# A change to a kernel

A Trainium2 kernel in Tile for eight cores. Each change is traced through the code before it is run; then its result is given, and at the end why.

## The inputs

From the reference program:

~~~python
kernel_name = 'mk_prb_d1_jaxref_r4_4ffff2'
~~~

The reference program's inputs, by name, type and shape, before any split over the cores:

~~~text
L0_attn_x: bfloat16 [16, 512, 256]
L0_attn_log_lambda: bfloat16 [64]
L0_attn_B_w: bfloat16 [64, 256]
L0_attn_C_w: bfloat16 [256, 64]
L0_attn_D_skip: bfloat16 [256]
L0_attn_ssm_norm_w: bfloat16 [256]
L0_attn_ffn_norm_w: bfloat16 [256]
L0_attn_w1: bfloat16 [688, 256]
L0_attn_w2: bfloat16 [256, 688]
L0_attn_w3: bfloat16 [688, 256]
L0_ffn_gate_w: bfloat16 [32, 256]
L0_ffn_gate_bias: bfloat16 [32]
L0_ffn_w_gate: bfloat16 [32, 128, 256]
L0_ffn_w_up: bfloat16 [32, 128, 256]
L0_ffn_w_down: bfloat16 [32, 256, 128]
L0_ffn_sh_gate: bfloat16 [256, 256]
L0_ffn_sh_up: bfloat16 [256, 256]
L0_ffn_sh_down: bfloat16 [256, 256]
~~~

## The kernel

This version passes the check below.

~~~python
import contextlib
import concourse.bass as bass
from concourse import mybir
from concourse.masks import make_identity
BF = mybir.dt.bfloat16
F32 = mybir.dt.float32
ALU = mybir.AluOpType
ACT = mybir.ActivationFunctionType
AX = mybir.AxisListType
P = 128
D = 256
NE = 32
FF = 688
NJ = 8
BLOCKS = [(0, 4), (4, 3), (7, 1)]
CORES = ("core_a", "core_b", "hbm")
GROUP = [list(range(8))]
def input_shard_spec():
    return {"L0_attn_x": (CORES, None, None)}
def kernel(tc, ins, outs):
    nc = tc.nc
    v, s, g, pe, sp = nc.vector, nc.scalar, nc.gpsimd, nc.tensor, nc.sync
    i = {k.replace("L0_", ""): a[tuple([slice(None)] * len(a.shape))] for k, a in ins.items()}
    out = outs[0][:, :, :].flatten_outer_dims()
    x = i["attn_x"].flatten_outer_dims()
    with contextlib.ExitStack() as st:
        const = st.enter_context(tc.sbuf_pool(name="const", bufs=1))
        wp = st.enter_context(tc.sbuf_pool(name="weights", bufs=1))
        act = st.enter_context(tc.sbuf_pool(name="act", bufs=1))
        tmp = st.enter_context(tc.sbuf_pool(name="tmp", bufs=3))
        work = st.enter_context(tc.sbuf_pool(name="work", bufs=4))
        apool = st.enter_context(tc.sbuf_pool(name="apool", bufs=12))
        cbp = st.enter_context(tc.sbuf_pool(name="cbp", bufs=9))
        dram = st.enter_context(tc.tile_pool(name="dram", bufs=1, space=bass.MemoryType.DRAM))
        pacc = st.enter_context(tc.psum_pool(name="pacc", bufs=1))
        pgu = st.enter_context(tc.psum_pool(name="pgu", bufs=4))
        psm = st.enter_context(tc.psum_pool(name="psm", bufs=2))
        x_sb = act.tile([P, NJ, D], BF, name="x_sb")
        xv = x.rearrange("(j p) d -> p j d", p=P)
        s.dma_start(out=x_sb[:, 0:2, :], in_=xv[:, 0:2, :])
        s.dma_start(out=x_sb[:, 2:4, :], in_=xv[:, 2:4, :])
        shg = wp.tile([P, 2, 256], BF, name="shg")
        shu = wp.tile([P, 2, 256], BF, name="shu")
        shd = wp.tile([P, 2, 256], BF, name="shd")
        gT = wp.tile([P, 2, NE], BF, name="gT")
        xT = act.tile([P, 2, 1024], BF, name="xT")
        BwT = wp.tile([P, 2, 64], BF, name="BwT")
        sp.dma_start_transpose(out=xT[:, :, 0:512], in_=x[0:512, :])
        sp.dma_start_transpose(out=gT[:], in_=i["ffn_gate_w"])
        sp.dma_start_transpose(out=shg[:], in_=i["ffn_sh_gate"])
        sp.dma_start_transpose(out=shu[:], in_=i["ffn_sh_up"])
        s.dma_start(out=x_sb[:, 4:8, :], in_=xv[:, 4:8, :])
        ident = const.tile([P, P], BF, name="ident")
        make_identity(nc, ident[:])
        ones = const.tile([P, 512], BF, name="ones")
        v.memset(ones[:], 1.0)
        mhalf = const.tile([P, 4], F32, name="mhalf")
        v.memset(mhalf[:], -0.5)
        warm = const.tile([P, 1], F32, name="warm")
        s.activation(out=warm[:], in_=ones[:, 0:1], func=ACT.Silu)
        lam = const.tile([64, 1], BF, name="lam")
        bias = const.tile([P, NE], BF, name="bias")
        s.dma_start(out=bias[:], in_=i["ffn_gate_bias"].rearrange("(o e) -> o e", o=1).to_broadcast([P, NE]))
        ssw = const.tile([P, 2], BF, name="ssw")
        ffw = const.tile([P, 2], BF, name="ffw")
        dsk = const.tile([P, D], BF, name="dsk")
        ssb = const.tile([P, D], BF, name="ssb")
        Cw = wp.tile([P, 2, 64], BF, name="Cw")
        w2r = wp.tile([P, 2, 48], BF, name="w2r")
        s.dma_start(out=lam[:], in_=i["attn_log_lambda"].rearrange("(n o) -> n o", o=1))
        s.dma_start(out=ssw[:], in_=i["attn_ssm_norm_w"].rearrange("(c p) -> p c", p=P))
        g.dma_start(out=dsk[:], in_=i["attn_D_skip"].rearrange("(o e) -> o e", o=1).to_broadcast([P, D]))
        g.dma_start(out=ssb[:], in_=i["attn_ssm_norm_w"].rearrange("(o e) -> o e", o=1).to_broadcast([P, D]))
        g.dma_start(out=Cw[:], in_=i["attn_C_w"].rearrange("(c p) n -> p c n", p=P))
        g.dma_start(out=ffw[:], in_=i["attn_ffn_norm_w"].rearrange("(c p) -> p c", p=P))
        g.dma_start(out=w2r[:], in_=i["attn_w2"].rearrange("(c p) f -> p c f", p=P)[:, :, 640:688])
        FP = 6 * P
        w1T = wp.tile([P, 2, FP], BF, name="w1T")
        w3T = wp.tile([P, 2, FP], BF, name="w3T")
        w2T = wp.tile([P, 6, D], BF, name="w2T")
        wgv = i["ffn_w_gate"].rearrange("e i h -> (e i) h")
        wuv = i["ffn_w_up"].rearrange("e i h -> (e i) h")
        wdv = i["ffn_w_down"].rearrange("e h i -> (e h) i")
        NW = 8
        EW = NE // NW
        wg, wu, wd = [], [], []
        for k in range(NW):
            a = wp.tile([P, 2, EW * P], BF, name=f"wg{k}")
            sp.dma_start_transpose(out=a[:], in_=wgv[k * EW * P:(k + 1) * EW * P, :])
            b = wp.tile([P, 2, EW * P], BF, name=f"wu{k}")
            sp.dma_start_transpose(out=b[:], in_=wuv[k * EW * P:(k + 1) * EW * P, :])
            if k == 0:
                sp.dma_start_transpose(out=shd[:], in_=i["ffn_sh_down"])
            c = wp.tile([P, 1, EW * D], BF, name=f"wd{k}")
            sp.dma_start_transpose(out=c[:], in_=wdv[k * EW * D:(k + 1) * EW * D, :])
            wg.append(a)
            wu.append(b)
            wd.append(c)
            if k == 1:
                sp.dma_start_transpose(out=xT[:, :, 512:1024], in_=x[512:1024, :])
                sp.dma_start_transpose(out=BwT[:], in_=i["attn_B_w"])
        sp.dma_start_transpose(out=w1T[:, :, 0:FF], in_=i["attn_w1"])
        sp.dma_start_transpose(out=w3T[:, :, 0:FF], in_=i["attn_w3"])
        sp.dma_start_transpose(out=w2T[:, 0:5, :], in_=i["attn_w2"][:, 0:640])
        wps = psm.tile([P, 512], F32, name="wps", tag="sm")
        for k in range(8):
            pe.matmul(wps[:], lhsT=ones[:, 0:P], rhs=ones[:], start=True, stop=True)
        mv = const.tile([P, NJ, 2], F32, name="mv")
        rstd = const.tile([P, NJ], F32, name="rstd")
        ve = const.tile([P, NJ], F32, name="ve")
        xn = act.tile([P, NJ, D], BF, name="xn")
        xnT = act.tile([P, 2, 1024], BF, name="xnT")
        def ln(j0, n):
            for j in range(j0, j0 + n):
                bs = tmp.tile([P, 6], F32, name="bs")
                v.bn_stats(out=bs[:], in_=x_sb[:, j, :])
                v.bn_aggr(out=mv[:, j, :], in_=bs[:])
            js = slice(j0, j0 + n)
            v.tensor_scalar_add(ve[:, js], mv[:, js, 1], 1e-5)
            g.tensor_tensor(out=rstd[:, js], in0=ve[:, js], in1=mhalf[:, 0:n], op=ALU.pow)
            for j in range(j0, j0 + n):
                v.tensor_scalar(out=xn[:, j, :], in0=x_sb[:, j, :], scalar1=mv[:, j, 0:1], scalar2=rstd[:, j:j + 1],
                                op0=ALU.subtract, op1=ALU.mult)
        def transposed(dst, src, j0, n, scale=None):
            pt = psm.tile([P, 2, n, P], BF, name="pt", tag="sm")
            for k in range(n):
                for c in range(2):
                    pe.transpose(pt[:, c, k, :], src[:, j0 + k, c * P:(c + 1) * P], ident[:])
            for c in range(2):
                d = dst[:, c, j0 * P:(j0 + n) * P]
                sv = pt[:, c, :, :].rearrange("p a b -> p (a b)")
                if scale is not None:
                    s.activation(out=d, in_=sv, func=ACT.Copy, scale=scale[:, c:c + 1])
                elif c == 0 or j0 >= 4:
                    s.copy(out=d, in_=sv)
                else:
                    v.tensor_copy(d, sv)
        ln(0, 2)
        ln(2, 2)
        wsum = const.tile([P, NE], F32, name="wsum")
        bias5 = const.tile([P, NE], F32, name="bias5")
        v.tensor_scalar_add(bias5[:], bias[:], 0.5)
        cd = [dram.tile([NE, 512], BF, name=f"cd{h}") for h in range(2)]
        BIG = 1e30
        sh3 = [P, 4, NE]
        def b3(a, n):
            return a.unsqueeze(2).to_broadcast([P, 4, n])
        def e3(a):
            return a.unsqueeze(1).to_broadcast(sh3)
        def route_steps(h):
            js = slice(4 * h, 4 * h + 4)
            R = {}
            def t(name, shape, dt=F32):
                R[name] = act.tile(shape, dt, name=f"{name}{h}", tag=f"r_{name}")
                return R[name]
            def s0():
                if h == 0:
                    ws = psm.tile([P, NE], F32, name="ws", tag="sm")
                    for c in range(2):
                        pe.matmul(ws[:], lhsT=ones[:, 0:P], rhs=gT[:, c, :], start=(c == 0), stop=(c == 1))
                    v.tensor_copy(wsum[:], ws[:])
                lg = psm.tile(sh3, F32, name="lg", tag="sm")
                for k in range(4):
                    j = 4 * h + k
                    for c in range(2):
                        pe.matmul(lg[:, k, :], lhsT=xT[:, c, j * P:(j + 1) * P], rhs=gT[:, c, :], start=(c == 0), stop=(c == 1))
                R["lg"] = lg
            def s1():
                lg = R["lg"]
                mw = t("mw", sh3)
                g.tensor_tensor(out=mw[:], in0=e3(wsum[:]), in1=b3(mv[:, js, 0], NE), op=ALU.mult)
                v.tensor_tensor(out=mw[:], in0=lg[:], in1=mw[:], op=ALU.subtract)
                v.tensor_tensor(out=mw[:], in0=mw[:], in1=b3(rstd[:, js], NE), op=ALU.mult)
                th = t("th", sh3)
                s.activation(out=th[:], in_=mw[:], func=ACT.Tanh, scale=0.5)
                scores = t("scores", sh3)
                g.tensor_scalar(out=scores[:], in0=th[:], scalar1=0.5, scalar2=0.5, op0=ALU.mult, op1=ALU.add)
                sc = t("sc", sh3)
                v.scalar_tensor_tensor(out=sc[:], in0=th[:], scalar=0.5, in1=e3(bias5[:]), op0=ALU.mult, op1=ALU.add)
            def s2():
                scp = R["sc"][:].rearrange("p j (g a b) -> p (j g) a b", a=2, b=2)
                hi = t("hi", [P, 32, 2])
                pr = t("pr", [P, 32, 2])
                v.tensor_tensor(out=hi[:], in0=scp[:, :, :, 0], in1=scp[:, :, :, 1], op=ALU.max)
                v.tensor_tensor(out=pr[:], in0=scp[:, :, :, 0], in1=scp[:, :, :, 1], op=ALU.add)
                gs = t("gs", [P, 32])
                g2 = t("g2", [P, 32])
                v.tensor_tensor(out=gs[:], in0=hi[:, :, 0], in1=hi[:, :, 1], op=ALU.add)
                v.tensor_tensor(out=g2[:], in0=pr[:, :, 0], in1=pr[:, :, 1], op=ALU.max)
                v.tensor_tensor(out=gs[:], in0=gs[:], in1=g2[:], op=ALU.max)
                gm = t("gm", [P, 32])
                gtop = t("gtop", [P, 4, 8])
                for k in range(4):
                    v.max(out=gtop[:, k, :], in_=gs[:, k * 8:(k + 1) * 8])
                v.memset(gtop[:, :, 4:8], -BIG)
                for k in range(4):
                    v.match_replace(out=gm[:, k * 8:(k + 1) * 8], in_to_replace=gtop[:, k, :], in_values=gs[:, k * 8:(k + 1) * 8],
                                    imm_value=BIG)
            def s3():
                msk = t("msk", sh3)
                v.scalar_tensor_tensor(out=msk[:].rearrange("p j (g a) -> p (j g) a", a=4),
                                       in0=R["gm"][:].unsqueeze(2).to_broadcast([P, 32, 4]), scalar=BIG,
                                       in1=R["sc"][:].rearrange("p j (g a) -> p (j g) a", a=4), op0=ALU.is_equal, op1=ALU.mult)
                top = t("top", [P, 4, 8])
                mr = t("mr", sh3)
                for k in range(4):
                    v.max(out=top[:, k, :], in_=msk[:, k, :])
                for k in range(4):
                    v.match_replace(out=mr[:, k, :], in_to_replace=top[:, k, :], in_values=msk[:, k, :], imm_value=BIG)
            def s4():
                cw = t("cw", sh3)
                v.scalar_tensor_tensor(out=cw[:], in0=R["mr"][:], scalar=BIG, in1=R["scores"][:], op0=ALU.is_equal, op1=ALU.mult)
                den = t("den", [P, 4])
                v.reduce_sum(out=den[:], in_=cw[:], axis=AX.X)
                v.tensor_scalar_add(den[:], den[:], 1e-20)
                v.reciprocal(den[:], den[:])
                comb = t("comb", sh3, BF)
                v.scalar_tensor_tensor(out=comb[:], in0=cw[:], scalar=2.5, in1=b3(den[:], NE), op0=ALU.mult, op1=ALU.mult)
                cps = psm.tile([NE, 512], BF, name="cps", tag="sm")
                for k in range(4):
                    pe.transpose(cps[:, k * P:(k + 1) * P], comb[:, k, :], ident[:])
                cT = t("cT", [NE, 512], BF)
                s.copy(out=cT[:], in_=cps[:])
                if h == 0:
                    for e4 in range(2):
                        tt = cbp.tile([P, 4, 512], BF, name="cb", tag="cb")
                        cbs[0, e4] = tt[:]
                        for k in range(4):
                            src = cT[e4 * 4 + k:e4 * 4 + k + 1, :]
                            g.dma_start(out=tt[:, k, :], in_=src.unsqueeze(1).to_broadcast([1, P, 512]))
                        if e4 == 0:
                            g.dma_start(out=cd[h][:], in_=cT[:])
                else:
                    g.dma_start(out=cd[h][:], in_=cT[:])
            return [s0, s1, s2, s3, s4]
        def load_cb(b, e4, eng):
            j0, nj = BLOCKS[b]
            T = nj * P
            t = cbp.tile([P, 2048], BF, name="cb", tag="cb")
            tv = t[:, 0:4 * T].rearrange("p (e t) -> p e t", e=4)
            h, jj = divmod(j0, 4)
            src = cd[h][e4 * 4:(e4 + 1) * 4, jj * P:jj * P + T]
            ins_ = eng.dma_start(out=tv, in_=src.unsqueeze(0).to_broadcast([P, 4, T]))
            return tv, ins_
        CwT = wp.tile([64, D], BF, name="CwT")
        dsw = const.tile([P, D], BF, name="dsw")
        lamf = const.tile([64, 1], F32, name="lamf")
        ffwf = const.tile([P, 2], F32, name="ffwf")
        v2 = const.tile([P, NJ], F32, name="v2")
        r2 = const.tile([P, NJ], F32, name="r2")
        ms = const.tile([P, NJ], F32, name="ms")
        r3 = const.tile([P, NJ], F32, name="r3")
        x2 = act.tile([P, NJ, D], F32, name="x2")
        xd = act.tile([P, 4, D], F32, name="xd")
        z = act.tile([P, NJ, D], BF, name="z")
        zT = act.tile([P, 2, 1024], BF, name="zT")
        hsT = {}
        def ssm_setup():
            s.activation(out=lamf[:], in_=lam[:], func=ACT.Tanh, scale=0.5)
            v.tensor_scalar(out=lamf[:], in0=lamf[:], scalar1=0.5, scalar2=0.5, op0=ALU.mult, op1=ALU.add)
            for c in range(2):
                v.tensor_scalar_mul(BwT[:, c, :], BwT[:, c, :], ssw[:, c:c + 1])
            g.tensor_tensor(out=dsw[:], in0=dsk[:], in1=ssb[:], op=ALU.mult)
            v.tensor_copy(ffwf[:], ffw[:])
            ctp = psm.tile([64, D], BF, name="ctp", tag="sm")
            for c in range(2):
                pe.transpose(ctp[:, c * P:(c + 1) * P], Cw[:, c, :], ident[:])
            s.copy(out=CwT[:], in_=ctp[:])
        def w2_tail():
            g.memset(w1T[:, :, FF:FP], 0.0)
            g.memset(w3T[:, :, FF:FP], 0.0)
            g.memset(w2T[:, 5, :], 0.0)
            w2p = psm.tile([48, D], BF, name="w2p", tag="sm")
            for c in range(2):
                pe.transpose(w2p[:, c * P:(c + 1) * P], w2r[:, c, :], ident[:])
            s.copy(out=w2T[0:48, 5, :], in_=w2p[:])
        def r2_step(h):
            js = slice(4 * h, 4 * h + 4)
            g.tensor_tensor(out=v2[:, js], in0=rstd[:, js], in1=rstd[:, js], op=ALU.mult)
            g.tensor_tensor(out=v2[:, js], in0=v2[:, js], in1=mv[:, js, 1], op=ALU.mult)
            g.tensor_scalar(out=v2[:, js], in0=v2[:, js], scalar1=1e-6, scalar2=None, op0=ALU.add)
            g.tensor_tensor(out=r2[:, js], in0=v2[:, js], in1=mhalf[:], op=ALU.pow)
        def xd_step(h):
            for k in range(4):
                j = 4 * h + k
                g.tensor_tensor(out=xd[:, j % 4, :], in0=xn[:, j, :], in1=dsw[:], op=ALU.mult)
                g.tensor_scalar(out=xd[:, j % 4, :], in0=xd[:, j % 4, :], scalar1=r2[:, j:j + 1], scalar2=None, op0=ALU.mult)
                g.tensor_tensor(out=xd[:, j % 4, :], in0=xd[:, j % 4, :], in1=xn[:, j, :], op=ALU.add)
        def scan_step(h):
            js = slice(4 * h, 4 * h + 4)
            bu = psm.tile([P, 4, 64], F32, name="bu", tag="sm")
            for k in range(4):
                j = 4 * h + k
                for c in range(2):
                    pe.matmul(bu[:, k, :], lhsT=xnT[:, c, j * P:(j + 1) * P], rhs=BwT[:, c, :], start=(c == 0), stop=(c == 1))
            bus = act.tile([P, 4, 64], BF, name=f"bus{h}")
            v.tensor_tensor(out=bus[:], in0=bu[:], in1=r2[:, js].unsqueeze(2).to_broadcast([P, 4, 64]), op=ALU.mult)
            bt = psm.tile([64, 512], BF, name="bt", tag="sm")
            for k in range(4):
                pe.transpose(bt[:, k * P:(k + 1) * P], bus[:, k, :], ident[:])
            hsT[h] = act.tile([64, 512], BF, name=f"hsT{h}")
            v.tensor_tensor_scan(out=hsT[h][:], data0=lamf[:].to_broadcast([64, 512]), data1=bt[:], initial=0.0,
                                 op0=ALU.mult, op1=ALU.add)
        def x2_step(j):
            h, k = divmod(j, 4)
            yp = psm.tile([P, D], F32, name="yp", tag="sm")
            pe.matmul(yp[:], lhsT=hsT[h][:, k * P:(k + 1) * P], rhs=CwT[:], start=True, stop=True)
            v.tensor_tensor(out=x2[:, j, :], in0=xd[:, j % 4, :], in1=yp[:], op=ALU.add)
            sq = tmp.tile([P, D], F32, name="sq")
            s.activation(out=sq[:], in_=x2[:, j, :], func=ACT.Square, accum_out=ms[:, j:j + 1])
        def z_step(h):
            js = slice(4 * h, 4 * h + 4)
            g.tensor_scalar(out=ms[:, js], in0=ms[:, js], scalar1=1.0 / D, scalar2=1e-6, op0=ALU.mult, op1=ALU.add)
            g.tensor_tensor(out=r3[:, js], in0=ms[:, js], in1=mhalf[:], op=ALU.pow)
            for k in range(4):
                j = 4 * h + k
                s.activation(out=z[:, j, :], in_=x2[:, j, :], func=ACT.Copy, scale=r3[:, j:j + 1])
        def base_step(h):
            for k in range(4):
                j = 4 * h + k
                g.tensor_tensor(out=x2[:, j, :], in0=x2[:, j, :], in1=x_sb[:, j, :], op=ALU.add)
        units = []
        for k in range(2):
            units.append(dict(wg=lambda c, k=k: shg[:, c, k * P:(k + 1) * P], wu=lambda c, k=k: shu[:, c, k * P:(k + 1) * P],
                              wd=shd[:, k, :], src=xnT, c=None))
        for e in range(NE):
            q, r = divmod(e, EW)
            units.append(dict(wg=lambda c, q=q, r=r: wg[q][:, c, r * P:(r + 1) * P], wu=lambda c, q=q, r=r: wu[q][:, c, r * P:(r + 1) * P],
                              wd=wd[q][:, 0, r * D:(r + 1) * D], src=xnT, c=e))
        for f in range(6):
            units.append(dict(wg=lambda c, f=f: w1T[:, c, f * P:(f + 1) * P], wu=lambda c, f=f: w3T[:, c, f * P:(f + 1) * P],
                              wd=w2T[:, f, :], src=zT, c=None))
        order = {1: units[0:2] + units[2:34] + units[34:40],
                 4: units[2:34] + units[0:2] + units[34:36] + units[36:40]}
        r0 = route_steps(0)
        r1 = route_steps(1)
        cbs = {}
        last_pool = []
        def cb_load(b, es, eng):
            for e4 in es:
                cbs[b, e4], ii = load_cb(b, e4, eng)
                last_pool.append(ii)
        bg = {
            (0, 2): [r0[4], lambda: cb_load(0, range(2, 8), g)],
            (0, 9): [lambda: ln(4, 2)],
            (0, 10): [lambda: ln(6, 2)],
            (0, 11): [ssm_setup, lambda: r2_step(0)],
            (0, 12): [lambda: xd_step(0)],
            (0, 13): [lambda: transposed(xnT, xn, 4, 4)],
            (0, 14): [lambda: scan_step(0)],
            (0, 16): [lambda: x2_step(0)],
            (0, 17): [lambda: x2_step(1)],
            (0, 18): [lambda: x2_step(2)],
            (0, 19): [lambda: x2_step(3)],
            (0, 21): [lambda: z_step(0), w2_tail],
            (0, 23): [lambda: transposed(zT, z, 0, 4, ffwf), lambda: base_step(0)],
            (0, 25): [r1[0], r1[1]],
            (0, 27): [r1[2]],
            (0, 29): [r1[3]],
            (0, 31): [r1[4], lambda: cb_load(1, range(0, 8), g)],
            (0, 33): [lambda: r2_step(1), lambda: xd_step(1)],
            (1, 2): [lambda: scan_step(1)],
            (1, 4): [lambda: x2_step(4)],
            (1, 5): [lambda: x2_step(5)],
            (1, 6): [lambda: x2_step(6)],
            (1, 7): [lambda: x2_step(7)],
            (1, 9): [lambda: z_step(1)],
            (1, 11): [lambda: transposed(zT, z, 4, 4, ffwf), lambda: base_step(1)],
            (1, 20): [lambda: cb_load(2, range(0, 8), g)],
        }
        r0[0]()
        transposed(xnT, xn, 0, 2)
        transposed(xnT, xn, 2, 2)
        r0[1]()
        r0[2]()
        r0[3]()
        last = {}
        every = [act.tile([P, 8, n, D], BF, name=f"every{b}") for b, (j0, n) in enumerate(BLOCKS)]
        mine = [act.tile([P, n, D], BF, name=f"mine{b}") for b, (j0, n) in enumerate(BLOCKS)]
        def block(b):
            j0, nj = BLOCKS[b]
            T = nj * P
            t0 = j0 * P
            G = 512 // T
            if b == 2:
                acc = [psm.tile([P, 2, D], F32, name="acc2", tag="sm")]
            else:
                acc = [pacc.tile([P, 2, D], F32, name=f"acc{b}_{k}", tag=f"acc{k}") for k in range(2)]
            us = order[G]
            nb = len(us) // G
            for ub in range(nb):
                grp = us[ub * G:(ub + 1) * G]
                with contextlib.ExitStack() as es:
                    if (b, ub) != (0, 2):
                        for ii in last.values():
                            es.enter_context(tc.issue_after(ii.ins))
                    for f in bg.get((b, ub), []):
                        f()
                gp = pgu.tile([P, G, T], F32, name="gp", tag="gu")
                up = pgu.tile([P, G, T], F32, name="up", tag="gu")
                for dst, key in ((gp, "wg"), (up, "wu")):
                    for k, u in enumerate(grp):
                        for c in range(2):
                            pe.matmul(dst[:, k, :], lhsT=u[key](c), rhs=u["src"][:, c, t0:t0 + T], start=(c == 0), stop=(c == 1))
                sg = work.tile([P, G, T], BF, name="sg", tag="sg")
                last["act"] = s.activation(out=sg[:], in_=gp[:], func=ACT.Silu)
                a = apool.tile([P, G, T], BF, name="a", tag="a")
                last["dve"] = v.tensor_tensor(out=a[:], in0=sg[:], in1=up[:], op=ALU.mult)
                if grp[0]["c"] is not None:
                    e = grp[0]["c"]
                    a2 = work.tile([P, G, T], BF, name="a2", tag="a2")
                    v.tensor_tensor(out=a2[:], in0=a[:], in1=cbs[b, e // 4][:, e % 4:e % 4 + G, :], op=ALU.mult)
                    a = a2
                for k, u in enumerate(grp):
                    ui = ub * G + k
                    for jj in range(nj):
                        pe.matmul(acc[jj // 2][:, jj % 2, :], lhsT=a[:, k, jj * P:(jj + 1) * P], rhs=u["wd"],
                                  start=(ui == 0 and jj % 2 == 0), stop=(ui == len(us) - 1), skip_group_check=True)
            for jj in range(nj):
                v.tensor_tensor(out=mine[b][:, jj, :], in0=acc[jj // 2][:, jj % 2, :], in1=x2[:, j0 + jj, :], op=ALU.add)
        ov = out.rearrange("(r j p) d -> p r j d", r=8, p=P)
        def store(cc, b, engs):
            j0, nj = BLOCKS[b]
            cc.wait_inc(cc.sems[b], 16, acquire=[every[b][:]])
            n = 8 // len(engs)
            for k, eng in enumerate(engs):
                for r in range(k * n, (k + 1) * n):
                    eng.dma_start(out=ov[:, r, j0:j0 + nj, :], in_=every[b][:, r, :, :])
        block(0)
        tc.hold_ready_signals(GROUP, last_pool[-1].ins)
        with tc.collective(replica_groups=GROUP, shared_outs=[t[:] for t in every], sems=len(BLOCKS)) as cc:
            for b in range(len(BLOCKS)):
                if b:
                    block(b)
                cc.remote_dma_broadcast_einops(every[b][:], mine[b][:], remote_sem=cc.sems[b], repeat="R p j f -> S p R j f")
            store(cc, 0, [sp])
            store(cc, 1, [sp])
            store(cc, 2, [sp, s])
~~~

## The check

Each version is built for the chip and then run in the instruction-level simulator with its race detector on. The run must end, and the outputs must be finite and agree with the reference within bounds. A version can fail by a data race, a semaphore race, a deadlock, NaN or inf, wrong values, a read of memory that it has not written, or a refusal by the build. The simulator fills memory that was never written with NaN and refuses most reads of bytes that still belong to an earlier tile. Tile gives a tile its slot at its first write; tiles of one tag take their slots in the order in which the code first writes them, while other ready work may be reordered; a deadlock over slots is found when the kernel is built.

## Change 1, to the kernel above

~~~diff
--- before.py
+++ after.py
@@ -37,7 +37,9 @@
         psm = st.enter_context(tc.psum_pool(name="psm", bufs=2))
         x_sb = act.tile([P, NJ, D], BF, name="x_sb")
         xv = x.rearrange("(j p) d -> p j d", p=P)
-        s.dma_start(out=x_sb[:, 0:2, :], in_=xv[:, 0:2, :])
+        order_pool = contextlib.ExitStack()
+        order_pool.enter_context(tc.manual_schedule(engines={mybir.EngineType.Pool}))
+        sp.dma_start(out=x_sb[:, 0:2, :], in_=xv[:, 0:2, :])
         s.dma_start(out=x_sb[:, 2:4, :], in_=xv[:, 2:4, :])
         shg = wp.tile([P, 2, 256], BF, name="shg")
         shu = wp.tile([P, 2, 256], BF, name="shu")
@@ -50,10 +52,10 @@
         sp.dma_start_transpose(out=shg[:], in_=i["ffn_sh_gate"])
         sp.dma_start_transpose(out=shu[:], in_=i["ffn_sh_up"])
         s.dma_start(out=x_sb[:, 4:8, :], in_=xv[:, 4:8, :])
+        ones = const.tile([P, 512], BF, name="ones")
+        v.memset(ones[:], 1.0)
         ident = const.tile([P, P], BF, name="ident")
         make_identity(nc, ident[:])
-        ones = const.tile([P, 512], BF, name="ones")
-        v.memset(ones[:], 1.0)
         mhalf = const.tile([P, 4], F32, name="mhalf")
         v.memset(mhalf[:], -0.5)
         warm = const.tile([P, 1], F32, name="warm")
@@ -102,9 +104,15 @@
         sp.dma_start_transpose(out=w1T[:, :, 0:FF], in_=i["attn_w1"])
         sp.dma_start_transpose(out=w3T[:, :, 0:FF], in_=i["attn_w3"])
         sp.dma_start_transpose(out=w2T[:, 0:5, :], in_=i["attn_w2"][:, 0:640])
-        wps = psm.tile([P, 512], F32, name="wps", tag="sm")
-        for k in range(8):
-            pe.matmul(wps[:], lhsT=ones[:, 0:P], rhs=ones[:], start=True, stop=True)
+        wps = pgu.tile([P, 512], F32, name="wps", tag="gu")
+        def warm_up(n, after=None):
+            with contextlib.ExitStack() as es:
+                if after is not None:
+                    es.enter_context(tc.issue_after(after.ins))
+                for k in range(n):
+                    ii = pe.matmul(wps[:], lhsT=ones[:, 0:P], rhs=ones[:], start=True, stop=True)
+            return ii
+        warm_up(8)
         mv = const.tile([P, NJ, 2], F32, name="mv")
         rstd = const.tile([P, NJ], F32, name="rstd")
         ve = const.tile([P, NJ], F32, name="ve")
@@ -125,7 +133,7 @@
             pt = psm.tile([P, 2, n, P], BF, name="pt", tag="sm")
             for k in range(n):
                 for c in range(2):
-                    pe.transpose(pt[:, c, k, :], src[:, j0 + k, c * P:(c + 1) * P], ident[:])
+                    ii = pe.transpose(pt[:, c, k, :], src[:, j0 + k, c * P:(c + 1) * P], ident[:])
             for c in range(2):
                 d = dst[:, c, j0 * P:(j0 + n) * P]
                 sv = pt[:, c, :, :].rearrange("p a b -> p (a b)")
@@ -135,6 +143,7 @@
                     s.copy(out=d, in_=sv)
                 else:
                     v.tensor_copy(d, sv)
+            return ii
         ln(0, 2)
         ln(2, 2)
         wsum = const.tile([P, NE], F32, name="wsum")
@@ -163,7 +172,7 @@
                 for k in range(4):
                     j = 4 * h + k
                     for c in range(2):
-                        pe.matmul(lg[:, k, :], lhsT=xT[:, c, j * P:(j + 1) * P], rhs=gT[:, c, :], start=(c == 0), stop=(c == 1))
+                        R["mm"] = pe.matmul(lg[:, k, :], lhsT=xT[:, c, j * P:(j + 1) * P], rhs=gT[:, c, :], start=(c == 0), stop=(c == 1))
                 R["lg"] = lg
             def s1():
                 lg = R["lg"]
@@ -232,7 +241,7 @@
                             g.dma_start(out=cd[h][:], in_=cT[:])
                 else:
                     g.dma_start(out=cd[h][:], in_=cT[:])
-            return [s0, s1, s2, s3, s4]
+            return [s0, s1, s2, s3, s4, R]
         def load_cb(b, e4, eng):
             j0, nj = BLOCKS[b]
             T = nj * P
@@ -255,12 +264,13 @@
         z = act.tile([P, NJ, D], BF, name="z")
         zT = act.tile([P, 2, 1024], BF, name="zT")
         hsT = {}
+        def dsw_step():
+            g.tensor_tensor(out=dsw[:], in0=dsk[:], in1=ssb[:], op=ALU.mult)
         def ssm_setup():
             s.activation(out=lamf[:], in_=lam[:], func=ACT.Tanh, scale=0.5)
             v.tensor_scalar(out=lamf[:], in0=lamf[:], scalar1=0.5, scalar2=0.5, op0=ALU.mult, op1=ALU.add)
             for c in range(2):
                 v.tensor_scalar_mul(BwT[:, c, :], BwT[:, c, :], ssw[:, c:c + 1])
-            g.tensor_tensor(out=dsw[:], in0=dsk[:], in1=ssb[:], op=ALU.mult)
             v.tensor_copy(ffwf[:], ffw[:])
             ctp = psm.tile([64, D], BF, name="ctp", tag="sm")
             for c in range(2):
@@ -280,8 +290,8 @@
             g.tensor_tensor(out=v2[:, js], in0=v2[:, js], in1=mv[:, js, 1], op=ALU.mult)
             g.tensor_scalar(out=v2[:, js], in0=v2[:, js], scalar1=1e-6, scalar2=None, op0=ALU.add)
             g.tensor_tensor(out=r2[:, js], in0=v2[:, js], in1=mhalf[:], op=ALU.pow)
-        def xd_step(h):
-            for k in range(4):
+        def xd_step(h, ks=range(4)):
+            for k in ks:
                 j = 4 * h + k
                 g.tensor_tensor(out=xd[:, j % 4, :], in0=xn[:, j, :], in1=dsw[:], op=ALU.mult)
                 g.tensor_scalar(out=xd[:, j % 4, :], in0=xd[:, j % 4, :], scalar1=r2[:, j:j + 1], scalar2=None, op0=ALU.mult)
@@ -308,11 +318,12 @@
             v.tensor_tensor(out=x2[:, j, :], in0=xd[:, j % 4, :], in1=yp[:], op=ALU.add)
             sq = tmp.tile([P, D], F32, name="sq")
             s.activation(out=sq[:], in_=x2[:, j, :], func=ACT.Square, accum_out=ms[:, j:j + 1])
-        def z_step(h):
+        def r3_step(h):
             js = slice(4 * h, 4 * h + 4)
             g.tensor_scalar(out=ms[:, js], in0=ms[:, js], scalar1=1.0 / D, scalar2=1e-6, op0=ALU.mult, op1=ALU.add)
             g.tensor_tensor(out=r3[:, js], in0=ms[:, js], in1=mhalf[:], op=ALU.pow)
-            for k in range(4):
+        def z_step(h, ks):
+            for k in ks:
                 j = 4 * h + k
                 s.activation(out=z[:, j, :], in_=x2[:, j, :], func=ACT.Copy, scale=r3[:, j:j + 1])
         def base_step(h):
@@ -342,35 +353,42 @@
                 last_pool.append(ii)
         bg = {
             (0, 2): [r0[4], lambda: cb_load(0, range(2, 8), g)],
-            (0, 9): [lambda: ln(4, 2)],
-            (0, 10): [lambda: ln(6, 2)],
-            (0, 11): [ssm_setup, lambda: r2_step(0)],
-            (0, 12): [lambda: xd_step(0)],
+            (0, 4): [dsw_step, lambda: r2_step(0), lambda: xd_step(0, [0])],
+            (0, 9): [ssm_setup, lambda: ln(4, 2), lambda: xd_step(0, [1])],
+            (0, 10): [lambda: ln(6, 2), lambda: xd_step(0, [2, 3])],
+            (0, 12): [lambda: scan_step(0)],
             (0, 13): [lambda: transposed(xnT, xn, 4, 4)],
-            (0, 14): [lambda: scan_step(0)],
-            (0, 16): [lambda: x2_step(0)],
-            (0, 17): [lambda: x2_step(1)],
-            (0, 18): [lambda: x2_step(2)],
-            (0, 19): [lambda: x2_step(3)],
-            (0, 21): [lambda: z_step(0), w2_tail],
-            (0, 23): [lambda: transposed(zT, z, 0, 4, ffwf), lambda: base_step(0)],
-            (0, 25): [r1[0], r1[1]],
-            (0, 27): [r1[2]],
+            (0, 15): [lambda: x2_step(0)],
+            (0, 16): [lambda: x2_step(1)],
+            (0, 17): [lambda: x2_step(2)],
+            (0, 18): [lambda: x2_step(3)],
+            (0, 20): [lambda: r3_step(0)],
+            (0, 21): [w2_tail],
+            (0, 22): [lambda: z_step(0, [0])],
+            (0, 23): [lambda: z_step(0, [1])],
+            (0, 24): [lambda: z_step(0, [2])],
+            (0, 25): [lambda: z_step(0, [3]), r1[0], r1[1]],
+            (0, 27): [lambda: transposed(zT, z, 0, 4, ffwf), r1[2]],
             (0, 29): [r1[3]],
             (0, 31): [r1[4], lambda: cb_load(1, range(0, 8), g)],
-            (0, 33): [lambda: r2_step(1), lambda: xd_step(1)],
+            (0, 33): [lambda: base_step(0), lambda: r2_step(1), lambda: xd_step(1)],
             (1, 2): [lambda: scan_step(1)],
             (1, 4): [lambda: x2_step(4)],
             (1, 5): [lambda: x2_step(5)],
             (1, 6): [lambda: x2_step(6)],
             (1, 7): [lambda: x2_step(7)],
-            (1, 9): [lambda: z_step(1)],
-            (1, 11): [lambda: transposed(zT, z, 4, 4, ffwf), lambda: base_step(1)],
+            (1, 9): [lambda: r3_step(1)],
+            (1, 11): [lambda: z_step(1, [0, 1])],
+            (1, 12): [lambda: z_step(1, [2, 3])],
+            (1, 14): [lambda: transposed(zT, z, 4, 4, ffwf), lambda: base_step(1)],
             (1, 20): [lambda: cb_load(2, range(0, 8), g)],
         }
         r0[0]()
-        transposed(xnT, xn, 0, 2)
-        transposed(xnT, xn, 2, 2)
+        warm_up(4, r0[5]["mm"])
+        t0_ = transposed(xnT, xn, 0, 2)
+        warm_up(1, t0_)
+        t1_ = transposed(xnT, xn, 2, 2)
+        warm_up(1, t1_)
         r0[1]()
         r0[2]()
         r0[3]()
@@ -427,6 +445,7 @@
                 for r in range(k * n, (k + 1) * n):
                     eng.dma_start(out=ov[:, r, j0:j0 + nj, :], in_=every[b][:, r, :, :])
         block(0)
+        order_pool.close()
         tc.hold_ready_signals(GROUP, last_pool[-1].ins)
         with tc.collective(replica_groups=GROUP, shared_outs=[t[:] for t in every], sems=len(BLOCKS)) as cc:
             for b in range(len(BLOCKS)):
~~~

### Trace

1. The diff, hunk by hunk.
- x_sb hunk: opens `tc.manual_schedule(engines={mybir.EngineType.Pool})` in a separate `order_pool` stack; x_sb columns 0:2 now load from `sp`.
- ident hunk: `ones` and its memset move above `make_identity`.
- wps hunk: `wps` moves from psm tag "sm" to pgu tag "gu"; `warm_up(n, after)` wraps its matmuls.
- `transposed` returns its last transpose; `R["mm"]` keeps the last logit matmul; `route_steps` returns R as a sixth item.
- `dsw` leaves `ssm_setup` for `dsw_step`; `xd_step` takes `ks`; `z_step` splits into `r3_step(h)` and `z_step(h, ks)`.
- bg table: new trips for many block-0 steps, and for z/zT in block 1.
- Prologue: `warm_up(4, ...)`, then `warm_up(1, ...)` after each transpose.
- `order_pool.close()` comes after `block(0)`.

2. PSUM space. `wps` is [128, 512] fp32, 2048 bytes, one bank. pacc has acc0 and acc1 (2 banks), "gu" has 4, "sm" has 2, making 8. The Trainium skill's PSUM page gives 8 banks of 2 KiB per partition, so this fits exactly, and no pool changed size.

3. "gu" slots. The order of first writes is wps, gp(0), up(0), gp(1), up(1). The fourth later tile, up(1), needs the slot of wps. Could wps still be held then? Its last writer is the second `warm_up(1, t1_)`, traced before `block(0)`. That matmul must follow t1_, the last transpose of xn columns 2 and 3, which needs `ln(2, 2)` and a psm slot; neither depends on any gp or up. The slot is therefore released without help from block 0. Nothing reads wps, so its value does not matter, and `start=True` writes harm no open group because the bank is its own.

4. "sm" slots in the prologue. Without wps the order is ws, lg, pt, pt. ws is freed by `v.tensor_copy(wsum[:], ws[:])`. lg stays until the subtract in s1. Pt 1 takes the slot of ws; pt 2 can take it again once `s.copy` and `v.tensor_copy` have drained pt 1. One slot suffices while lg is live. s1 then needs `mw` from Pool, which depends on wsum and mv only, so lg is released too.

5. `issue_after` edges. `warm_up(4, r0[5]["mm"])`: s0 has run by then, so `R["mm"]` exists and is a PE instruction; the callers all have n of at least 1, so `ii` is bound. The edges run forward in trace order on PE, so they close no cycle. Index 5 is R; the bg table uses only indices 0 to 4, so R is never called as a function.

6. Pool in program order. Could Pool block on something that needs a later Pool instruction? The order is: identity work, five DMAs, pow of `ln(0,2)` and `ln(2,2)`, `mw`, `scores`, then at (0,2) the cT broadcasts with the cd[0] write after the first four, then loads e4 2..7. Those wait on cT from ACT, which follows from `scores` and the DVE routing, all earlier. At (0,4): dsw, r2, xd[0], from dsk, ssb, rstd, mv and xn of columns 0 to 3. At (0,9): pow for columns 4:6, xd[1]. At (0,10): pow for 6:8, xd[2], xd[3]. All inputs come from earlier instructions.

7. The hardest Pool wait is `cb_load(1, range(0, 8), g)` at (0,31). Tag "cb" has 9 slots; block 0 holds 8. The first new tile takes the ninth; the other seven need cb(0,0) to cb(0,6). Block 0 has T=512 and G=1, so expert e runs at trip e+2; cb(0,6) is last read at e=27, trip 29. That multiply needs nothing from Pool after trip 31. Then (0,33) queues base_step, r2 and xd behind those loads; trips 30 to 33 use cb(0,7) and no later Pool result. Trips 34 to 39 read zT and w2T, whose `w2_tail` memsets stand at (0,21), ahead of the load. The end of block 0 reads x2 after base_step(0), which waits only on those loads. No cycle appears.

8. Block 2's load at (1,20): block 1 has T=384, G=512//384=1. It takes the slot of cb(0,7) and those of cb(1,0) to cb(1,6), the last freed at trip 29. This lies after `order_pool.close()`, and block 1's progress past trip 20 needs no Pool result behind it: base_step(1) and r3_step(1) come earlier.

9. Are moved reads still behind their writes? `scan_step(0)` at (0,12) reads xnT columns 0:512 from the prologue, BwT scaled at (0,9), r2 from (0,4), lamf from (0,9): all written. `transposed(xnT, xn, 4, 4)` at 13 writes another range, after `ln` at 9 and 10. `x2_step(0..3)` at 15 to 18 reads hsT[0], CwT from (0,9), and xd[0..3], complete at 10. `r3_step(0)` at 20 follows all four ms columns. z at 22, 23, 24, 25 reads x2 and r3; zT is transposed at 27, where ffwf (trip 9) is ready. Block 0 first reads zT at trip 34.

10. Does base_step(0) spoil z by overwriting x2? It is now at 33, after the last z at 25, so Tile orders the write behind those reads; `mine` is added after trip 39. xd_step(1), also at 33, overwrites xd[0..3] after x2_step(3) at 18 read them.

11. "sm" in the new trips: ctp at 9, bu and bt at 12, pt at 13, yp at 15 to 18, w2p at 21, lg at 25 with s1 in the same trip, pt at 27, cps at 31. At most two overlap. lg(1) needs mw(1) on Pool at 25, ahead of the trip-31 loads.

12. Block 1: x2_step(4..7) at 4 to 7, r3 at 9, z at 11 and 12, zT and base at 14; zT is read from trip 34. Block 2 reads zT columns 896:1024, also written there.

13. Operands. New engine uses: `sp.dma_start` of x_sb is a plain HWDGE load of a type the Trainium skill's DMA page allows beside transposes. The other Pool instructions are the same SBUF operations, none on PSUM. Moving the `ones` memset only changes DVE order. Whether the builder's manual order adds any further restriction is not visible in these lines.

14. Forecast: a pass. The riskiest new access is the program-ordered Pool load of block 1's tiles at (0,31), closed by the last read of cb(0,6) at trip 29 and by `w2_tail` standing at trip 21. What remains is unseen behaviour of the manual schedule, whose likeliest failure would be a deadlock at build.

Verdict before the run: it passes the check (chance of passing: 86 in 100).

### Result

The version passed the check.

## Why change 1 passed

A near version read memory that it had not written, or went out of bounds:

~~~text
concourse.bass_interp.WorkerFailure: Worker process crashed during simulation: 1 (exit code 1), 2 (exit code 1), 3 (exit code 1), 4 (exit code 1), 5 (exit code 1), 6 (exit code 1), 7 (exit code 1), 8 (exit code 1)
Worker 1 raised RuntimeError: Attempt to read data for sbuf tensor dsw_266 (id: 64) accessed memory that's uninitialized
(The other workers' errors are in this exception's `raised`, and on stderr.)
~~~

From that version to this one:

~~~diff
--- before.py
+++ after.py
@@ -265,4 +265,6 @@
         zT = act.tile([P, 2, 1024], BF, name="zT")
         hsT = {}
+        def dsw_step():
+            g.tensor_tensor(out=dsw[:], in0=dsk[:], in1=ssb[:], op=ALU.mult)
         def ssm_setup():
             s.activation(out=lamf[:], in_=lam[:], func=ACT.Tanh, scale=0.5)
@@ -270,5 +272,4 @@
             for c in range(2):
                 v.tensor_scalar_mul(BwT[:, c, :], BwT[:, c, :], ssw[:, c:c + 1])
-            g.tensor_tensor(out=dsw[:], in0=dsk[:], in1=ssb[:], op=ALU.mult)
             v.tensor_copy(ffwf[:], ffw[:])
             ctp = psm.tile([64, D], BF, name="ctp", tag="sm")
@@ -353,5 +354,5 @@
         bg = {
             (0, 2): [r0[4], lambda: cb_load(0, range(2, 8), g)],
-            (0, 4): [lambda: r2_step(0), lambda: xd_step(0, [0])],
+            (0, 4): [dsw_step, lambda: r2_step(0), lambda: xd_step(0, [0])],
             (0, 9): [ssm_setup, lambda: ln(4, 2), lambda: xd_step(0, [1])],
             (0, 10): [lambda: ln(6, 2), lambda: xd_step(0, [2, 3])],
~~~

The easiest place to break is the move of `xd_step` ahead of `ssm_setup`. Trip `(0, 4)` now runs `xd_step(0, [0])`, whose first line multiplies `xn[:, j, :]` by `dsw[:]`. In the passing kernel `dsw` was written in `ssm_setup` at `(0, 11)` and `xd_step(0)` read it at `(0, 12)`, so list order protected it. Here `ssm_setup` stands at `(0, 9)`, five trips after the first read.

The line that keeps it right is `(0, 4): [dsw_step, lambda: r2_step(0), lambda: xd_step(0, [0])]`: `dsw_step` writes `dsw` from `dsk` and `ssb`, and the two loads are issued near the top. `r2` is likewise written before use.

The near version lacked `dsw_step` at `(0, 4)` and left the product in `ssm_setup`. Its message, "sbuf tensor dsw_266 ... accessed memory that's uninitialized", names `dsw`; the message names no instruction, but only `xd_step` reads `dsw`, and `xd_step(0, [0])` is its only call ahead of `ssm_setup`, so that call is the reader. The deciding rule is the stated check's failure on a read of memory not yet written: the read needs a write earlier in the code, because a dependency is made only on a write already traced. The rest of the schedule holds too: the `(0, 31)` loads need slots whose last reads end at trip 29.

On a chip. No chip run of this version is shown, and a pass in the simulator leaves that open.

The trace in hindsight. Step 6 decided it: "At (0,4): dsw, r2, xd[0], from dsk, ssb", with the inputs earlier. The forecast's own "riskiest new access" was instead the `(0, 31)` load, so the `dsw` order was closed but not singled out. Step 7 is false in "which waits only on those loads": `base_step(0)` rewrites `x2`, so it also waits for the `x2_step` writes and the `z_step` reads, as step 10 says; all stand by trip 25, so the conclusion stands. The pass settles step 13's and step 14's open doubt about `manual_schedule`: this build found no deadlock. Those two steps rested partly on unseen builder behaviour.

To carry over. When a schedule table moves a reader such as `xd_step` to an earlier trip, check for each operand that its writer was moved to the same trip or before, and stands ahead of it in the list.
